# A change to a kernel

A Trainium2 kernel in raw Bass. Each change is traced through the code before it is run; then its result is given, and at the end why.

## The inputs

From the reference program:

~~~python
kernel_name = 'mk_seq_postln_d1_jaxref_r4_5cb9ad'
_drawn_inputs = setup_inputs
def setup_inputs(seed: int=0):
    np.random.seed(seed)
    _w = jnp.asarray
    def _L0_attn_setup():
        import jax, jax.numpy as jnp
        import numpy as np
        B, S, E, H = (2, 512, 256, 16)
        D = E // H
        key = jax.random.key(seed)
        ks = jax.random.split(key, 8)
        hidden_states = jax.random.normal(ks[0], (B, S, E), dtype=jnp.float32)
        Wq = jax.random.normal(ks[1], (E, E), dtype=jnp.float32) * 0.02
        Wk = jax.random.normal(ks[2], (E, E), dtype=jnp.float32) * 0.02
        Wv = jax.random.normal(ks[3], (E, E), dtype=jnp.float32) * 0.02
        bq = jnp.zeros((E,), jnp.float32)
        bk = jnp.zeros((E,), jnp.float32)
        bv = jnp.zeros((E,), jnp.float32)
        eye = jnp.eye(E, dtype=jnp.float32)
        Wfq = eye + jax.random.normal(ks[4], (E, E), dtype=jnp.float32) * 0.02
        Wfk = eye + jax.random.normal(ks[5], (E, E), dtype=jnp.float32) * 0.02
        bfq = jnp.zeros((E,), jnp.float32)
        bfk = jnp.zeros((E,), jnp.float32)
        return dict(hidden_states=hidden_states, Wq=Wq, bq=bq, Wk=Wk, bk=bk, Wv=Wv, bv=bv, Wfq=Wfq, bfq=bfq, Wfk=Wfk, bfk=bfk)
    _L0_attn_in = _L0_attn_setup()
    def _L0_ffn_setup():
        import jax, jax.numpy as jnp
        import numpy as np
        B, S, D, T = (4, 1024, 256, 8)
        key = jax.random.key(seed)
        k1, k2, k3, k4 = jax.random.split(key, 4)
        x = jax.random.normal(k1, (B, S, D), dtype=jnp.float32)
        tile_sigs = jax.random.normal(k2, (T, D), dtype=jnp.float32)
        bound = 1.0 / np.sqrt(D)
        W = jax.random.uniform(k3, (T, D, D), minval=-bound, maxval=bound, dtype=jnp.float32)
        b = jax.random.uniform(k4, (T, D), minval=-bound, maxval=bound, dtype=jnp.float32)
        return {'x': x, 'tile_sigs': tile_sigs, 'W': W, 'b': b}
    _L0_ffn_in = _L0_ffn_setup()
    _d = {'L0_attn_hidden_states': _L0_attn_in['hidden_states'], 'L0_attn_Wq': _L0_attn_in['Wq'], 'L0_attn_bq': _L0_attn_in['bq'], 'L0_attn_Wk': _L0_attn_in['Wk'], 'L0_attn_bk': _L0_attn_in['bk'], 'L0_attn_Wv': _L0_attn_in['Wv'], 'L0_attn_bv': _L0_attn_in['bv'], 'L0_attn_Wfq': _L0_attn_in['Wfq'], 'L0_attn_bfq': _L0_attn_in['bfq'], 'L0_attn_Wfk': _L0_attn_in['Wfk'], 'L0_attn_bfk': _L0_attn_in['bfk'], 'L0_ffn_tile_sigs': _L0_ffn_in['tile_sigs'], 'L0_ffn_W': _L0_ffn_in['W'], 'L0_ffn_b': _L0_ffn_in['b']}
    _x0 = _d['L0_attn_hidden_states']
    _d['L0_attn_hidden_states'] = jax.random.normal(jax.random.fold_in(jax.random.key(seed), 1), (4, 1024, 256), dtype=_x0.dtype)
    del _x0
    return _d
def setup_inputs(seed=0):
    import zlib
    import numpy as np
    out = dict(_drawn_inputs(seed))
    spreads = {'L0_attn_bq': (0.0, 0.8),
     'L0_attn_bk': (0.0, 0.723),
     'L0_attn_bv': (0.0, 0.1),
     'L0_attn_bfq': (0.0, 0.414),
     'L0_attn_bfk': (0.0, 0.8)}
    factors = {'L0_attn_Wq': 3.13, 'L0_attn_Wfq': 3.15}
    for name, (base, spread) in spreads.items():
        noise = np.random.default_rng([zlib.crc32(name.encode()), seed]).standard_normal(out[name].shape)
        drawn = base * np.exp(spread * noise) if base else spread * noise
        out[name] = jnp.asarray(drawn.astype(out[name].dtype))
    for name, factor in factors.items():
        out[name] = (out[name] * factor).astype(out[name].dtype)
    return out
~~~

## The kernel

This version passes the check below. Parts that the changes do not touch are left out, as marked.

~~~python
from contextlib import ExitStack
import concourse.bass as bass
from concourse import mybir
F32 = mybir.dt.float32
F32R = mybir.dt.float32r
F16 = mybir.dt.float16
I32 = mybir.dt.int32
ALU = mybir.AluOpType
ACT = mybir.ActivationFunctionType
AX = mybir.AxisListType.X
P = 128
HEADS = 16
# ... lines 13 to 53 stand in the diff
        out.setdefault(slot_of(i) + lag, []).append(i)
    return out
def build(nc, x, xT, Wq, Wk, WfqT, WfkT, WvT, bq, bk, bv, bfq, bfk, sigsT, W, b, out):
    N, E = x.shape
    X = W.shape[0]
    BATCHES = 4
    assert NT == N // P == BATCHES * BATCH and E == 2 * P
    assert EXPERT_TILES == (N + X * (P - 1)) // P == sum(ROW_TILES)
    for cut, first, count in zip(CUTS[:-1], PHASE_FIRST, ROW_TILES):
        assert first + count <= (cut * P - X * (P - P // P) + X - 1) // P
    HW = E // HEADS
    HH = HEADS // 2
    KVW = P + HH
# ... lines 67 to 78 stand in the diff
            return ctx.enter_context(nc.sbuf_tensor(name, shape, dt))
        def sem(name):
            return ctx.enter_context(nc.semaphore(name))
        def sems(name, n):
            return [sem(f"{name}{i}") for i in range(n)]
        x_sb = sb("x_sb", [P, X_RING, E])
        xT_sb = sb("xT_sb", [P, 2, 2, CHUNK * P])
# ... lines 86 to 93 stand in the diff
        bv_row = sb("bv_row", [P, E])
        w_raw = sb("w_raw", [P, 4, 2, E])
        b_col = sb("b_col", [P, 2, 2])
        b_wide = sb("b_wide", [P, 2, 2, P])
        bf_row = sb("bf_row", [P, 2, E])
        ident = sb("ident", [P, P])
        head_mask = sb("head_mask", [P, HH])
        before = sb("before", [P, P], F16)
# ... lines 102 to 108 left out
        iota_i = sb("iota_i", [P, 2 * X], I32)
        iota_j = sb("iota_j", [P, MOST], I32)
        j_f = sb("j_f", [P, MOST])
# ... lines 112 to 119 stand in the diff
        ekn = sb("ekn", [P, E_RING, E])
        esum = sb("esum", [P, 2, E])
        gT_sb = sb("gT_sb", [P, 2, E])
        ksum = sb("ksum", [P, 2])
# ... lines 124 to 130 stand in the diff
        stats = sb("stats", [P, NT, 6])
        mv = sb("mv", [P, NT, 2])
        lnv = sb("lnv", [P, NT])
        rstd = sb("rstd", [P, NT])
        nmr = sb("nmr", [P, NT])
        x1 = sb("x1", [P, NT, ROW])
# ... lines 137 to 153 left out
        skipped = sb("skipped", [P, MOST, X])
        off_f = sb("off_f", [P, MOST])
# ... lines 156 to 162 stand in the diff
        xs_id = sb("xs_id", [P, EXPERT_TILES], I32)
        xsT = sb("xsT", [P, 4, 2, P])
        yc = sb("yc", [P, Y_RING, E])
        c_stats = sb("c_stats", [P, EXPERT_TILES, 6])
        c_mv = sb("c_mv", [P, EXPERT_TILES, 2])
        c_lnv = sb("c_lnv", [P, EXPERT_TILES])
        c_rstd = sb("c_rstd", [P, EXPERT_TILES])
        c_nmr = sb("c_nmr", [P, EXPERT_TILES])
        o_sb = sb("o_sb", [P, Y_RING, E])
        assert X ** WORD <= 1 << 24
        low = [ctx.enter_context(nc.psum_tensor(f"bank{i}", [P, 512], F32)) for i in range(3)]
        pair_banks = ctx.enter_context(nc.psum_tensor("pair_banks", [P, 2, 512], F32))
# ... lines 175 to 181 stand in the diff
        score_ps = bank[6][:, 0:GROUP_MOST * X].rearrange("p (t e) -> p t e", t=GROUP_MOST)
        rank_ps = bank[6][:, GROUP_MOST * X:2 * GROUP_MOST * X].rearrange("p (t e) -> p t e", t=GROUP_MOST)
        count_ps = bank[6][:, 2 * GROUP_MOST * X:2 * GROUP_MOST * X + X]
# ... lines 185 to 195 stand in the diff
        def f_ps(n):
            return bank[f_bank(n)][:, 0:E]
        def xsT_ps(n):
            return bank[xsT_bank(n)][:, 0:E].rearrange("p (c t) -> p c t", c=2)
        wk_loaded, wq_loaded, wv_loaded = sem("wk_loaded"), sem("wq_loaded"), sem("wv_loaded")
# ... lines 201 to 203 left out
        b_widened, fold_ready, fold_high, fold_saved = sem("b_widened"), sem("fold_ready"), sem("fold_high"), sem("fold_saved")
        xT_loaded, x_loaded = sems("xT_loaded", 2), sems("x_loaded", X_RING // CHUNK)
        xTs_high, xTs_ready = sem("xTs_high"), sem("xTs_ready")
        proj_ready, neg_ready, exp_ready = sem("proj_ready"), sem("neg_ready"), sem("exp_ready")
# ... lines 208 to 210 left out
        eT_ready, eT_saved, ctx_ready = sem("eT_ready"), sem("eT_saved"), sem("ctx_ready")
# ... lines 212 to 218 left out
        rows_stored = sems("rows_stored", len(CUTS))
        count_ready, count_read, table_step = sem("count_ready"), sem("count_read"), sem("table_step")
        row_tab_ready, expert_tab_ready = sem("row_tab_ready"), sem("expert_tab_ready")
        pads_ready, pads_stored = sem("pads_ready"), sem("pads_stored")
        xs_loaded, xs_id_saved = sems("xs_loaded", XS_RING), sem("xs_id_saved")
# ... lines 224 to 226 left out
        out_stored = sems("out_stored", Y_RING)
        CONSTS = 11 + WORD
        def halves(ap):
            return ap.rearrange("(c p) w -> p c w", c=2)
        def in_all(ap):
            return ap.rearrange("(o w) -> o w", o=1).to_broadcast([P, ap.shape[0]])
        def pair_of(p):
            return slice(2 * p, 2 * p + 2)
        def ring_pair(p, ring):
            return slice(2 * p % ring, 2 * p % ring + 2)
        def esums(t):
            return t // BATCH * (BATCH - 1) + max(t % BATCH, 1)
        def phase_of(cut_list, t):
# ... lines 240 to 262 stand in the diff
        tiles_c, norms_c = at(c_slot, EXPERT_TILES), at(norm_slot, EXPERT_TILES)
        cut_at = {group_slot(g): k for k, g in enumerate(CUT_GROUP)}
        def scatter_slot(t):
            g = max(g for g in range(len(GROUP_SIZES)) if GROUP_FIRST[g] <= t)
            return group_slot(g) + 15 + t - GROUP_FIRST[g]
        scatters = at(scatter_slot, NT)
        block = ctx.enter_context(nc.Block())
        @block.sync
        def _(sp):
            def load_xT(c):
                if c >= 2:
                    sp.wait_ge(xTs_ready, CHUNK * (c - 1))
                sp.dma_start(xT_sb[:, c % 2, :, :], halves(xT[:, c * CHUNK * P:(c + 1) * CHUNK * P])
                             ).then_inc(xT_loaded[c % 2], 16)
            def load_x(c):
                ring = X_RING // CHUNK
                if c >= ring:
                    sp.wait_ge(y_ready, CHUNK // 2 * (c - ring + 1))
                sp.dma_start(x_sb[:, c % ring * CHUNK:c % ring * CHUNK + CHUNK, :],
                             x[c * CHUNK * P:(c + 1) * CHUNK * P, :].rearrange("(t p) e -> p t e", p=P)
                             ).then_inc(x_loaded[c % ring], 16)
# ... lines 284 to 296 stand in the diff
            for c in range(2, NT // CHUNK):
                load_xT(c)
                load_x(c)
                if c == 3:
                    for h in range(2):
                        sp.dma_start(w_sb[:, h, :].rearrange("p (x e) -> p x e", x=X),
                                     W[:, h * P:(h + 1) * P, :].rearrange("x p e -> p x e")).then_inc(wx_loaded, 16)
                if c == 4:
                    sp.dma_start(bias_sb[:, :], in_all(b.rearrange("x e -> (x e)"))).then_inc(wx_loaded, 16)
# ... lines 306 to 308 left out
            for k, (first_n, count) in enumerate(zip(PHASE_FIRST, ROW_TILES)):
                last = k == len(CUTS) - 1
                if last:
                    sp.wait_ge(pads_ready, 1)
                    for e in range(X):
                        end = sp.value_load(pad_tab[0:1, e:e + 1], min_val=0, max_val=FILL)
                        sp.dma_start(rows[bass.ds(end, P), :], filler[:, :]).then_inc(pads_stored, 16)
                sp.wait_ge(row_tab_ready, k + 1)
                for n in range(first_n, first_n + count):
                    if n % GROUP == 0:
                        start = first_rows(n, GROUP)
                    if n == first_n:
                        sp.wait_ge(rows_stored[k], 16 * (CUTS[k] - (CUTS[k - 1] if k else 0)))
                        if last:
                            sp.wait_ge(pads_stored, 16 * X)
                            sp.wait_ge(fill_stored, 16)
                    if n >= XS_RING and n % GROUP == 0:
                        sp.wait_ge(xs_id_saved, n // GROUP - XS_RING // GROUP + 1)
                    sp.dma_start(xs[:, n % XS_RING, :], rows[bass.ds(start[n % GROUP], P), :]
                                 ).then_inc(xs_loaded[n % XS_RING], 16)
            for slot in range(Y_RING):
                sp.wait_ge(out_stored[slot], 16 * len(range(slot, EXPERT_TILES, Y_RING)))
        @block.gpsimd
        def _(pool):
# ... lines 333 to 359 left out
            pool.iota(x1[:, :, E].bitcast(I32), pattern=[[P, NT]], base=0, channel_multiplier=1).then_inc(consts_v, 1)
# ... lines 361 to 363 left out
            def expert_weights(c):
                pool.wait_ge(wx_loaded, 48)
                v = w_sb[:, c, :].rearrange("p (x e) -> p x e", x=X)[:, :, c * P:(c + 1) * P]
                pool.tensor_tensor(v, v, ident[:, None, :].to_broadcast([P, X, P]), ALU.add).then_inc(w_ready, 1)
            def sum_keys(t):
# ... lines 369 to 379 left out
                pool.tensor_tensor(esum[:, b % 2, :], first_in, ekn[:, t % E_RING, :], ALU.add).then_inc(esum_ready, 1)
            def scatter_x1(t):
# ... lines 382 to 384 left out
                pool.indirect_dma_start(
                    out=rows, out_offset=bass.IndirectOffsetOnAxis(ap=row_of[:, t:t + 1], axis=0),
                    in_=x1[:, t, :], in_offset=None, bounds_check=last_row,
                    oob_is_err=False).then_inc(rows_stored[phase_of(CUTS, t)], 16)
            def scatter_out(n):
                pool.wait_ge(xs_id_saved, n // GROUP + 1)
                pool.wait_ge(f_normed, n + 1)
                pool.indirect_dma_start(
                    out=out, out_offset=bass.IndirectOffsetOnAxis(ap=xs_id[:, n:n + 1], axis=0),
# ... lines 394 to 403 stand in the diff
                    scatter_out(n)
        @block.scalar
# ... lines 406 to 417 stand in the diff
                    act.wait_ge(g_done, t - E_RING + 1)
                    act.wait_ge(esum_ready, esums(t - E_RING))
                act.activation(ekn[:, t % E_RING, :], ek[:, t % 2, :], ACT.Copy,
                               scale=rz[:, t % 2:t % 2 + 1]).then_inc(ekn_ready, 1)
            def deviations(p):
                act.wait_ge(mv_ready, p + 1)
                act.activation(lnv[:, pair_of(p)], mv[:, pair_of(p), 1], ACT.Ln, bias=eps[:, 0:1]).then_inc(lnv_ready, 1)
                act.wait_ge(lnv_ready, p + 1)
                act.activation(rstd[:, pair_of(p)], lnv[:, pair_of(p)], ACT.Exp, scale=-0.5).then_inc(rstd_ready, 1)
            def save_x1T(p):
# ... lines 428 to 430 left out
                act.copy(x1T[:, p % 2], x1T_ps).then_inc(x1T_saved, 1)
            def save_gT(b):
                act.wait_ge(g_done, BATCH * (b + 1))
                if b:
                    act.wait_ge(kv_ready, b)
                act.copy(gT_sb[:, :, :], gT_ps).then_inc(gT_saved, 1)
            def normalise(t):
# ... lines 438 to 454 stand in the diff
                    act.wait_ge(f_ready, n - 3)
                act.copy(xsT[:, n % 4], xsT_ps(n)).then_inc(xsT_saved, 1)
                if ends_group(n):
                    first_n, last_n = group_of(n)[0], group_of(n)[-1]
                    act.copy(xs_id[:, group_cols(n)],
                             xs[:, first_n % XS_RING:last_n % XS_RING + 1, E].bitcast(I32)).then_inc(xs_id_saved, 1)
            def expert_deviations(n):
                cols = group_cols(n)
                act.wait_ge(f_mv, n // GROUP + 1)
                act.activation(c_lnv[:, cols], c_mv[:, cols, 1], ACT.Ln, bias=eps[:, 0:1]).then_inc(f_lnv, 1)
                act.wait_ge(f_lnv, n // GROUP + 1)
                act.activation(c_rstd[:, cols], c_lnv[:, cols], ACT.Exp, scale=-0.5).then_inc(f_rstd, 1)
            def normalise_expert(n):
                slot = n % Y_RING
                act.wait_ge(f_nmr, n // GROUP + 1)
                if n >= Y_RING:
                    act.wait_ge(out_stored[slot], 16 * (n // Y_RING))
                act.activation(o_sb[:, slot, :], yc[:, slot, :], ACT.Identity, scale=c_rstd[:, n:n + 1],
# ... lines 473 to 482 stand in the diff
                    save_x1T(p)
                for b in kvs.get(S + 1, ()):
                    save_gT(b)
# ... lines 486 to 496 stand in the diff
                    normalise_expert(n)
        @block.vector
        def _(dve):
# ... lines 500 to 506 stand in the diff
                dve.wait_ge(fold_high, i + 1)
                dve.tensor_tensor(wc[:, 1], fold, wc[:, 0], ALU.subtract).then_inc(fold_saved, 1)
                dve.wait_ge(fold_ready, 2 * i + 2)
                dve.tensor_tensor(row[:, :], fold_row_ps, bf_row[:, i], ALU.add).then_inc(fold_saved, 1)
# ... lines 511 to 523 left out
            def split(t):
                part = xT_sb[:, t // CHUNK % 2, :, t % CHUNK * P:(t % CHUNK + 1) * P]
# ... lines 526 to 547 stand in the diff
            def key_values(b):
                dve.wait_ge(kv_ready, b + 1)
                if b >= 2:
                    dve.wait_ge(ctx_ready, BATCH * (b - 1))
# ... lines 552 to 555 left out
                for h in range(2):
                    dve.scalar_tensor_tensor(out=kv_tmp[:, h, :], in0=bv_row[:, h * P:(h + 1) * P],
                                             scalar=ksum[:, h:h + 1], in1=kv_ps[:, h, :],
                                             op0=ALU.mult, op1=ALU.add).then_inc(kv_biased, 1)
# ... lines 560 to 567 left out
            def denominators(p):
                dve.wait_ge(ctx_ready, 2 * p + 2)
                dve.reciprocal(rden[:, p % 2], ctx_pair[:, :, :, P:KVW]).then_inc(rden_ready, 1)
# ... lines 571 to 576 left out
            def add_tokens(p):
                dve.wait_ge(ctxn_ready, p + 1)
                if 2 * p >= Y_RING:
                    dve.wait_ge(x1_ready, 2 * p + 2 - Y_RING)
                dve.tensor_tensor(y[:, ring_pair(p, Y_RING), :], ctxn[:, p % 2], x_sb[:, ring_pair(p, X_RING), :],
                                  ALU.add).then_inc(y_ready, 1)
            def statistics(t):
                dve.wait_ge(y_ready, t // 2 + 1)
                dve.bn_stats(stats[:, t, :], y[:, t % Y_RING, :]).then_inc(stats_ready, 1)
            def moments(p):
                dve.wait_ge(stats_ready, 2 * p + 2)
                dve.bn_aggr(mv[:, 2 * p, :], stats[:, 2 * p, :])
                dve.bn_aggr(mv[:, 2 * p + 1, :], stats[:, 2 * p + 1, :]).then_inc(mv_ready, 1)
            def shifts(p):
                dve.wait_ge(rstd_ready, p + 1)
                dve.scalar_tensor_tensor(out=nmr[:, pair_of(p)], in0=mv[:, pair_of(p), 0], scalar=-1.0,
                                         in1=rstd[:, pair_of(p)], op0=ALU.mult, op1=ALU.mult).then_inc(nmr_ready, 1)
            def route(g):
                size, hot = GROUP_SIZES[g], onehot[:, g % 2, 1:1 + GROUP_SIZES[g], :]
                dve.wait_ge(scored, (GROUP_FIRST[g] + size) // 2)
# ... lines 597 to 615 left out
            def place(g):
# ... lines 617 to 619 left out
                with nc.allow_low_precision(reason="whole numbers below 2048 are exact"):
                    dve.tensor_reduce(onehot[:, 1 - g % 2, 0, :],
                                      onehot[:, g % 2, 0:1 + size, :].rearrange("p t x -> p x t"),
                                      AX, ALU.add).then_inc(carry_ready, 1)
                yield
                dve.wait_ge(at_row_ready, g + 1)
                with nc.allow_low_precision(reason="row numbers are whole"):
                    dve.tensor_reduce(row_of[:, GROUP_FIRST[g]:GROUP_FIRST[g] + size], at_row[:, 0:size, :],
                                      AX, ALU.add).then_inc(row_ready, 1)
# ... lines 629 to 634 left out
            def tables(k):
                J, first_n, last = ROW_TILES[k], PHASE_FIRST[k], k == len(CUTS) - 1
                words = -(-J // WORD)
# ... lines 638 to 681 left out
                step(dve.scalar_tensor_tensor(out=packed[:, 0:whole].rearrange("p (k i) -> p k i", i=WORD),
                                              in0=exp_f[:, 0:whole].rearrange("p (k i) -> p k i", i=WORD),
                                              scalar=float(X - 1),
                                              in1=place_value[:, None, :].to_broadcast([P, words, WORD]),
                                              op0=ALU.min, op1=ALU.mult))
                yield
                stepped()
                step(dve.tensor_reduce(packed_f[:, 0:words], packed[:, 0:whole].rearrange("p (k i) -> p k i", i=WORD),
# ... lines 690 to 696 stand in the diff
                    yield
                    stepped()
                    step(dve.tensor_tensor(taken[:, :], taken[:, :], used[:, :], ALU.add))
# ... lines 700 to 704 left out
            def add_bias(n, word):
                dve.wait_ge(f_ready, n + 1)
                if n >= Y_RING:
                    dve.wait_ge(f_normed, n - Y_RING + 1)
                dve.tensor_tensor(yc[:, n % Y_RING, :], f_ps(n), bias_sb[:, expert_columns(word, n)],
                                  ALU.add).then_inc(f_biased, 1)
            def expert_shifts(n):
                cols = group_cols(n)
                dve.wait_ge(f_rstd, n // GROUP + 1)
                dve.scalar_tensor_tensor(out=c_nmr[:, cols], in0=c_mv[:, cols, 0], scalar=-1.0,
                                         in1=c_rstd[:, cols], op0=ALU.mult, op1=ALU.mult).then_inc(f_nmr, 1)
            def expert_statistics(n):
                dve.wait_ge(f_biased, n + 1)
                dve.bn_stats(c_stats[:, n, :], yc[:, n % Y_RING, :]).then_inc(f_stats, 1)
            def expert_moments(n):
                for i in group_of(n):
                    dve.wait_ge(f_stats, i + 1)
                    last = dve.bn_aggr(c_mv[:, i, :], c_stats[:, i, :])
                last.then_inc(f_mv, 1)
# ... lines 724 to 731 stand in the diff
                    routing = route(g)
                for g in groups.get(S - 14, ()):
                    routing = place(g)
                if S - 16 in cut_at:
# ... lines 736 to 742 stand in the diff
                for p in pairs.get(S - 4, ()):
                    denominators(p)
                next(routing, None)
                for p in pairs.get(S - 4, ()):
# ... lines 747 to 787 stand in the diff
        @block.tensor
        def _(pe):
            def fold(i, loaded):
                pe.wait_ge(loaded, 64)
                for c in range(2):
                    for m in range(2):
                        last = pe.matmul(fold_ps[:, c * E:(c + 1) * E], w_raw[:, 2 * i, m, c * P:(c + 1) * P],
                                         w_raw[:, 2 * i + 1, m, :], start=(m == 0), stop=(m == 1))
                last.then_inc(fold_ready, 1)
                pe.wait_ge(b_widened, i + 1)
                for m in range(2):
                    last = pe.matmul(fold_row_ps, b_wide[:, i, m, :], w_raw[:, 2 * i + 1, m, :],
                                     start=(m == 0), stop=(m == 1))
                last.then_inc(fold_ready, 1)
            def keep_warm(count):
# ... lines 803 to 820 stand in the diff
                if t % CHUNK == 0:
                    ring = X_RING // CHUNK
# ... lines 823 to 827 left out
                for c in range(2):
                    last = pe.matmul(gT_ps[:, c, :], x_sb[:, t % X_RING, c * P:(c + 1) * P], ekn[:, t % E_RING, :],
                                     start=(k == 0 and c == 0), stop=(k == BATCH - 1), skip_group_check=True)
                last.then_inc(g_done, 1)
            def key_values(b):
# ... lines 833 to 839 left out
                pe.wait_ge(esum_ready, (b + 1) * (BATCH - 1))
                for h in range(2):
                    last = pe.matmul(ksum_ps[:, h:h + 1], esum[:, b % 2, h * P:(h + 1) * P], one_col[:, :],
# ... lines 843 to 849 stand in the diff
                    last = pe.transpose(eT_ps[:, c, :], eq[:, t % E_RING, c * P:(c + 1) * P], ident[:, :])
                last.then_inc(eT_ready, 1)
            def contexts(t):
                pe.wait_ge(eT_saved, t + 1)
                if t >= 2:
                    pe.wait_ge(ctxn_ready, t // 2)
# ... lines 856 to 862 stand in the diff
                pe.wait_ge(x1_ready, 2 * p + 2)
                if p:
                    pe.wait_ge(x1T_saved, p)
                for t in range(2):
                    for c in range(2):
                        last = pe.transpose(x1T_ps[:, t, c, :], x1[:, 2 * p + t, c * P:(c + 1) * P], ident[:, :])
                last.then_inc(x1T_ready, 1)
            def scores(p):
# ... lines 871 to 879 left out
                for t in range(2):
                    for c in range(2):
                        last = pe.matmul(score_ps[:, 2 * p + t - GROUP_FIRST[g], :], x1T[:, p % 2, t, c, :],
                                         sign[:, c, :], start=(c == 0), stop=(c == 1))
                last.then_inc(scored, 1)
# ... lines 885 to 904 left out
            def expert_transposes(n):
                pe.wait_ge(xs_loaded[n % XS_RING], 16 * (n // XS_RING + 1))
# ... lines 907 to 911 left out
                elif xsT_bank(n) == 2:
                    pe.wait_ge(eT_saved, NT)
                else:
                    pe.wait_ge(ctxn_ready, PAIRS)
                for c in range(2):
                    last = pe.transpose(xsT_ps(n)[:, c, :], xs[:, n % XS_RING, c * P:(c + 1) * P], ident[:, :])
                last.then_inc(xsT_ready, 1)
            def expert_products(n, word):
                pe.wait_ge(xsT_saved, n + 1)
                m = last_in_bank(f_bank, n)
# ... lines 922 to 928 stand in the diff
                    last = pe.matmul(f_ps(n), xsT[:, n % 4, c, :], w_sb[:, c, expert_columns(word, n)],
                                     start=(c == 0), stop=(c == 1))
                last.then_inc(f_ready, 1)
            pe.wait_ge(ones_ready, 1)
# ... lines 933 to 948 stand in the diff
                for p in pairs.get(S - 11, ()):
                    scores(p)
                for b in kvs.get(S, ()):
                    key_values(b)
                for g in groups.get(S - 13, ()):
# ... lines 954 to 967 stand in the diff
    import numpy as np
    import concourse.bacc as bacc
    from concourse.bass_utils import run_bass_kernel_spmd
    a = {k.split("_", 2)[2]: np.asarray(v) for k, v in inputs.items()}
    B, S, E = a["hidden_states"].shape
# ... lines 973 to 989 left out
~~~

## The check

Each version is built for the chip and then run in the instruction-level simulator with its race detector on. The run must end, and the outputs must be finite and agree with the reference within bounds. A version can fail by a data race, a semaphore race, a deadlock, NaN or inf, wrong values, a read of memory that it has not written, or a refusal by the build. The simulator fills memory that was never written with NaN and refuses most reads of bytes that still belong to an earlier tile. The race detector takes semaphore waits and drains, with what follows from them, as order. Queue order serves between TensorE's matmuls and transposes, except in the row-tile case below; on another engine it does not order a compute instruction's write after an earlier compute instruction's read, whatever the distance. It also counts as data races, when nothing orders them, two engines on one PSUM bank and 32-partition quadrant, reads included; two matmuls from different row tiles of one tiling mode into one bank and quadrant; and two Pool instructions in which different Q7 cores both read or both write the same 16 partitions, the cores being counted from each operand's start partition. A wait on an engine's compute instruction covers its earlier compute instructions. Most reads of SBUF or PSUM bytes last written under another tensor's name are refused, padding included.

## Change 1, to the kernel above

~~~diff
--- before.py
+++ after.py
@@ -13,41 +13,48 @@
 EPS = 1e-5
 BATCH = 8
 CHUNK = 4
-def key_slot(t):
-    return t if t <= BATCH else 2 * t - BATCH
-def query_slot(t):
-    return 2 * t + BATCH + 1
+NT = 32
+def front_slot(t):
+    return 2 * t
 def pair_slot(p):
-    return query_slot(2 * p + 1)
-NT = 32
-FRONTS = sorted([(key_slot(t), "k", t) for t in range(NT)] + [(query_slot(t), "q", t) for t in range(NT)])
-FRONT_AT = {slot: (i, kind, t) for i, (slot, kind, t) in enumerate(FRONTS)}
-LAST_FRONT_OF_BANK = {}
-for _i, (_slot, _kind, _t) in enumerate(FRONTS):
-    LAST_FRONT_OF_BANK[_slot % 2] = _i
+    return 4 * p + 20
+def ctx_slot(t):
+    return pair_slot(t // 2) + (1 if t % 2 == 0 else 3)
 def kv_slot(b):
-    return key_slot(BATCH * b + BATCH - 1) + 4
+    return front_slot(BATCH * b + BATCH - 1) + 5
 def g_slot(t):
     b = t // BATCH
-    return max(key_slot(t) + 2, kv_slot(b - 1) + 2 if b else 0)
+    return max(front_slot(t) + 3, kv_slot(b - 1) + 2 if b else 0)
 GROUP_SIZES = [8, 4, 4, 4, 4, 4, 4]
 GROUP_FIRST = [sum(GROUP_SIZES[:g]) for g in range(len(GROUP_SIZES))]
 GROUP_MOST = max(GROUP_SIZES)
 def group_slot(g):
     return pair_slot((GROUP_FIRST[g] + GROUP_SIZES[g]) // 2 - 1)
-CUTS = [16, 24, 32]
-ROW_TILES = [8, 8, 23]
-PHASE_FIRST = [0, 8, 16]
+CUTS = [16, 24, 28, 32]
+ROW_TILES = [8, 8, 4, 19]
+PHASE_FIRST = [sum(ROW_TILES[:k]) for k in range(len(CUTS))]
+WORD = 8
+WORD_FIRST = [sum(-(-c // WORD) for c in ROW_TILES[:k]) for k in range(len(CUTS) + 1)]
 EXPERT_TILES = 39
-CUT_GROUP = [GROUP_FIRST.index(c) - 1 if c < NT else len(GROUP_SIZES) - 1 for c in CUTS]
-EARLY = PHASE_FIRST[-1]
-EARLY_SLOT = 64
-LATE_SLOT = 98
-SLOTS = 136
+GROUP = 4
+CUT_GROUP = [max(g for g in range(len(GROUP_SIZES)) if GROUP_FIRST[g] < c) for c in CUTS]
+EARLY_SLOT = 72
+PACED = 12
+SLOTS = 150
 def c_slot(n):
-    return EARLY_SLOT + 2 * n if n < EARLY else LATE_SLOT + n - EARLY
+    return EARLY_SLOT + 2 * n if n < PACED else EARLY_SLOT + 2 * PACED + n - PACED
+def group_of(n):
+    return range(n - n % GROUP, min(n - n % GROUP + GROUP, EXPERT_TILES))
+def ends_group(n):
+    return n == group_of(n)[-1]
+def group_cols(n):
+    return slice(group_of(n)[0], group_of(n)[-1] + 1)
+NORM_SLOTS = []
+for _n in range(EXPERT_TILES):
+    _slot = c_slot(group_of(_n)[-1]) + 7 + (_n % GROUP) * (2 if _n < PACED else 1)
+    NORM_SLOTS.append(max([_slot] + [other + 1 for other in NORM_SLOTS[-1:]]))
 def norm_slot(n):
-    return c_slot(n) + (11 if n < EARLY else 8)
+    return NORM_SLOTS[n]
 def at(slot_of, count, lag=0):
     out = {}
     for i in range(count):
@@ -67,12 +74,10 @@
     ROW = E + 8
     REGION = N + P
     FILL = X * REGION
-    WORD = 8
-    WORDS = -(-EXPERT_TILES // WORD)
+    WORDS = WORD_FIRST[-1]
     MOST = 24
     PAIRS = NT // 2
-    XT_RING, X_RING, E_RING, Y_RING, XS_RING = 11, 16, 4, 8, 8
-    GROUP = 4
+    XT_RING, X_RING, E_RING, ET_RING, Y_RING, XS_RING = 4, 16, 4, 11, 8, 8
     rows = nc.dram_tensor("routed_rows", (FILL + P, ROW), F32, kind="Internal").ap()
     with ExitStack() as ctx:
         def sb(name, shape, dt=F32):
@@ -86,8 +91,7 @@
         xTs = sb("xTs", [P, XT_RING, 2, 2, P], F32R)
         w_sb = sb("w_sb", [P, 2, X * E])
         bias_sb = sb("bias_sb", [P, X * E])
-        wkc = sb("wkc", [P, 2, 2, E], F32R)
-        wqc = sb("wqc", [P, 2, 2, E], F32R)
+        wkq = sb("wkq", [P, 2, 2, 2, E], F32R)
         wvT_sb = sb("wvT_sb", [P, 2, E])
         bk_row = sb("bk_row", [P, E])
         bq_row = sb("bq_row", [P, E])
@@ -112,8 +116,8 @@
         falling = sb("falling", [P, GROUP_MOST, X])
         place_value = sb("place_value", [P, WORD])
         filler = sb("filler", [P, ROW])
-        neg_s = sb("neg_s", [P, 3, E])
-        neg_max = sb("neg_max", [P, 3])
+        neg_s = sb("neg_s", [P, 3, 2, E])
+        neg_max = sb("neg_max", [P, 3, 2])
         ek = sb("ek", [P, 2, E])
         zsum = sb("zsum", [P, 2])
         rz = sb("rz", [P, 2])
@@ -124,7 +128,7 @@
         kv_tmp = sb("kv_tmp", [P, 2, P])
         kvd = sb("kvd", [P, 2, 2, KVW])
         eq = sb("eq", [P, E_RING, E])
-        eT_sb = sb("eT_sb", [P, E_RING, 2, P])
+        eT_sb = sb("eT_sb", [P, ET_RING, 2, P])
         rden = sb("rden", [P, 2, 2, 2, HH])
         ctxn = sb("ctxn", [P, 2, 2, E])
         y = sb("y", [P, Y_RING, E])
@@ -156,7 +160,7 @@
         exp_f = sb("exp_f", [P, MOST])
         packed = sb("packed", [P, MOST])
         packed_f = sb("packed_f", [P, MOST // WORD])
-        row_tab = sb("row_tab", [P, WORDS * WORD], I32)
+        row_tab = sb("row_tab", [P, EXPERT_TILES + WORD], I32)
         expert_tab = sb("expert_tab", [P, WORDS], I32)
         pad_tab = sb("pad_tab", [P, X], I32)
         xs = sb("xs", [P, XS_RING, ROW])
@@ -175,7 +179,7 @@
         high = [ctx.enter_context(nc.psum_tensor(f"bank{i}", [P, 512], F32)) for i in range(5, 8)]
         bank = low + [pair_banks[:, i, :] for i in range(2)] + high
         fold_ps, fold_row_ps = bank[2][:, :], bank[6][:, 0:E]
-        proj_ps = [bank[0][:, 0:E], bank[1][:, 0:E]]
+        proj_ps = [bank[i][:, :].rearrange("p (k e) -> p k e", k=2) for i in range(2)]
         eT_ps = bank[2][:, 0:E].rearrange("p (c t) -> p c t", c=2)
         ctx_pair = pair_banks[:, :, 0:2 * KVW].rearrange("p t (h e) -> p t h e", h=2)
         x1T_ps = bank[5][:, :].rearrange("p (t c n) -> p t c n", t=2, c=2)
@@ -185,11 +189,10 @@
         gT_ps = bank[7][:, :].rearrange("p (c e) -> p c e", c=2)
         kv_ps = bank[7][:, 0:E].rearrange("p (h e) -> p h e", h=2)
         ksum_ps = bank[7][:, E:E + 2]
-        F_BANKS, XST_BANKS = (0, 1, 3), (7, 2, 4)
         def f_bank(n):
-            return F_BANKS[0] if n < EARLY else F_BANKS[n % 3]
+            return n % 2 if n < PHASE_FIRST[-1] else (0, 1, 3)[n % 3]
         def xsT_bank(n):
-            return XST_BANKS[0] if n < EARLY else XST_BANKS[n % 3]
+            return (2, 7)[n % 2] if n < PHASE_FIRST[-1] else (2, 7, 4)[n % 3]
         def last_in_bank(bank_of, n):
             same = [m for m in range(n) if bank_of(m) == bank_of(n)]
             return same[-1] if same else None
@@ -240,23 +243,20 @@
             return min(k for k, cut in enumerate(cut_list) if t < cut)
         def expert_phase(n):
             return max(k for k, first_n in enumerate(PHASE_FIRST) if first_n <= n)
-        def group_of(n):
-            return range(n - n % GROUP, min(n - n % GROUP + GROUP, EXPERT_TILES))
-        def ends_group(n):
-            return n == group_of(n)[-1]
-        def group_cols(n):
-            return slice(group_of(n)[0], group_of(n)[-1] + 1)
+        def starts_word(n):
+            return (n - PHASE_FIRST[expert_phase(n)]) % WORD == 0
         def load_experts(engine, n):
-            engine.wait_ge(expert_tab_ready, expert_phase(n) + 1)
-            return engine.value_load(expert_tab[0:1, n // WORD:n // WORD + 1], min_val=0, max_val=X ** WORD - 1)
+            k = expert_phase(n)
+            engine.wait_ge(expert_tab_ready, k + 1)
+            w = WORD_FIRST[k] + (n - PHASE_FIRST[k]) // WORD
+            return engine.value_load(expert_tab[0:1, w:w + 1], min_val=0, max_val=X ** WORD - 1)
         def expert_columns(word, n):
-            bits = X.bit_length() - 1
-            return bass.ds(((word >> (bits * (n % WORD))) & (X - 1)) * E, E)
-        def before_in(front):
-            slot = FRONTS[front][0]
-            return [i for i in range(front) if FRONTS[i][0] % 2 == slot % 2][-1:]
-        splits = at(key_slot, NT, -2)
-        queries, keys = at(query_slot, NT), at(key_slot, NT)
+            bits, i = X.bit_length() - 1, (n - PHASE_FIRST[expert_phase(n)]) % WORD
+            return bass.ds(((word >> (bits * i)) & (X - 1)) * E, E)
+        def projected(t):
+            return t + 2 if t else 1
+        splits = at(front_slot, NT, -2)
+        fronts, ctxs = at(front_slot, NT), at(ctx_slot, NT)
         pairs = at(pair_slot, PAIRS)
         groups = at(group_slot, len(GROUP_SIZES))
         gs, kvs = at(g_slot, NT), at(kv_slot, BATCHES)
@@ -284,13 +284,11 @@
             sp.dma_start(w_raw[:, 0], halves(Wk)).then_inc(wk_loaded, 16)
             sp.dma_start(w_raw[:, 1], halves(WfkT)).then_inc(wk_loaded, 16)
             load_xT(0)
+            sp.dma_start(w_raw[:, 2], halves(Wq)).then_inc(wq_loaded, 16)
+            sp.dma_start(w_raw[:, 3], halves(WfqT)).then_inc(wq_loaded, 16)
             load_x(0)
             load_xT(1)
             load_x(1)
-            sp.dma_start(w_raw[:, 2], halves(Wq)).then_inc(wq_loaded, 16)
-            sp.dma_start(w_raw[:, 3], halves(WfqT)).then_inc(wq_loaded, 16)
-            sp.dma_start(b_col[:, 1], bq).then_inc(wq_loaded, 16)
-            sp.dma_start(bf_row[:, 1], in_all(bfq)).then_inc(wq_loaded, 16)
             sp.dma_start(sigs[:, :, :], halves(sigsT)).then_inc(sigs_loaded, 16)
             sp.dma_start(wvT_sb[:, :, :], halves(WvT)).then_inc(wv_loaded, 16)
             sp.dma_start(bv_row[:, :], in_all(bv)).then_inc(wv_loaded, 16)
@@ -394,10 +392,10 @@
                     in_=o_sb[:, n % Y_RING, :], in_offset=None, bounds_check=last_token,
                     oob_is_err=False).then_inc(out_stored[n % Y_RING], 16)
             for S in range(SLOTS):
-                for t in keys.get(S - 2, ()):
+                for t in fronts.get(S - 3, ()):
                     sum_keys(t)
-                if S in (33, 35):
-                    expert_weights((S - 33) // 2)
+                if S in (36, 38):
+                    expert_weights((S - 36) // 2)
                 for t in scatters.get(S, ()):
                     scatter_x1(t)
                 for n in norms_c.get(S, ()):
@@ -406,12 +404,14 @@
         def _(act):
             act.dma_start(b_col[:, 0], bk).then_inc(wk_loaded, 16)
             act.dma_start(bf_row[:, 0], in_all(bfk)).then_inc(wk_loaded, 16)
+            act.dma_start(b_col[:, 1], bq).then_inc(wq_loaded, 16)
+            act.dma_start(bf_row[:, 1], in_all(bfq)).then_inc(wq_loaded, 16)
             act.preload_act_table_set("natural_log_exp_and_others")
             def save_eT(t):
                 act.wait_ge(eT_ready, t + 1)
-                if t >= E_RING:
-                    act.wait_ge(ctx_ready, t - E_RING + 1)
-                act.copy(eT_sb[:, t % E_RING], eT_ps).then_inc(eT_saved, 1)
+                if t >= ET_RING:
+                    act.wait_ge(ctx_ready, t - ET_RING + 1)
+                act.copy(eT_sb[:, t % ET_RING], eT_ps).then_inc(eT_saved, 1)
             def scale_keys(t):
                 act.wait_ge(rz_ready, t + 1)
                 if t >= E_RING:
@@ -438,17 +438,16 @@
                 act.wait_ge(nmr_ready, t // 2 + 1)
                 act.activation(x1[:, t, 0:E], y[:, t % Y_RING, :], ACT.Identity, scale=rstd[:, t:t + 1],
                                bias=nmr[:, t:t + 1]).then_inc(x1_ready, 1)
-            def exponents(i, kind, t):
-                act.wait_ge(neg_ready, i + 1)
-                if kind == "k":
-                    act.activation(ek[:, t % 2, :], neg_s[:, i % 3, :], ACT.Exp, scale=-1.0,
-                                   bias=neg_max[:, i % 3:i % 3 + 1],
-                                   accum_out=zsum[:, t % 2:t % 2 + 1]).then_inc(exp_ready, 1)
-                else:
-                    if t >= E_RING:
-                        act.wait_ge(eT_ready, t - E_RING + 1)
-                    act.activation(eq[:, t % E_RING, :], neg_s[:, i % 3, :], ACT.Exp, scale=-1.0,
-                                   bias=neg_max[:, i % 3:i % 3 + 1]).then_inc(exp_ready, 1)
+            def key_exponents(t):
+                act.wait_ge(neg_ready, 2 * t + 1)
+                act.activation(ek[:, t % 2, :], neg_s[:, t % 3, 0, :], ACT.Exp, scale=-1.0,
+                               bias=neg_max[:, t % 3, 0:1], accum_out=zsum[:, t % 2:t % 2 + 1]).then_inc(exp_ready, 1)
+            def query_exponents(t):
+                act.wait_ge(neg_ready, 2 * t + 2)
+                if t >= E_RING:
+                    act.wait_ge(eT_ready, t - E_RING + 1)
+                act.activation(eq[:, t % E_RING, :], neg_s[:, t % 3, 1, :], ACT.Exp, scale=-1.0,
+                               bias=neg_max[:, t % 3, 1:2]).then_inc(exp_ready, 1)
             def save_xsT(n):
                 act.wait_ge(xsT_ready, n + 1)
                 if n >= 4:
@@ -473,10 +472,10 @@
                                bias=c_nmr[:, n:n + 1]).then_inc(f_normed, 1)
             act.wait_ge(consts_v, 7)
             for S in range(SLOTS):
-                for t in queries.get(S - 2, ()):
+                for t in fronts.get(S - 1, ()):
+                    scale_keys(t)
+                for t in fronts.get(S - 3, ()):
                     save_eT(t)
-                for t in keys.get(S - 1, ()):
-                    scale_keys(t)
                 for p in pairs.get(S - 7, ()):
                     deviations(p)
                 for p in pairs.get(S - 10, ()):
@@ -486,11 +485,12 @@
                 for p in pairs.get(S - 8, ()):
                     normalise(2 * p)
                     normalise(2 * p + 1)
-                if S in FRONT_AT:
-                    exponents(*FRONT_AT[S])
-                for n in tiles_c.get(S, ()):
+                for t in fronts.get(S, ()):
+                    key_exponents(t)
+                    query_exponents(t)
+                for n in tiles_c.get(S - 1, ()):
                     save_xsT(n)
-                for n in tiles_c.get(S - 4, ()):
+                for n in tiles_c.get(S - 5, ()):
                     if ends_group(n):
                         expert_deviations(n)
                 for n in norms_c.get(S, ()):
@@ -500,7 +500,8 @@
             def widen(i, loaded):
                 dve.wait_ge(loaded, 64)
                 dve.tensor_copy(b_wide[:, i], b_col[:, i, :, None].to_broadcast([P, 2, P])).then_inc(b_widened, 1)
-            def save_fold(i, wc, row):
+            def save_fold(i, row):
+                wc = wkq[:, :, :, i, :]
                 fold = fold_ps.rearrange("p (c f) -> p c f", c=2)
                 dve.wait_ge(fold_ready, 2 * i + 1)
                 dve.tensor_copy(wc[:, 0], fold).then_inc(fold_high, 1)
@@ -526,22 +527,20 @@
                 if t % CHUNK == 0:
                     dve.wait_ge(xT_loaded[t // CHUNK % 2], 16 * (t // CHUNK // 2 + 1))
                 if t >= XT_RING:
-                    dve.wait_ge(proj_ready, FRONT_AT[query_slot(t - XT_RING)][0] + 1)
+                    dve.wait_ge(proj_ready, t - XT_RING + 2)
                 dve.tensor_copy(xTs[:, t % XT_RING, 0], part).then_inc(xTs_high, 1)
                 dve.wait_ge(xTs_high, t + 1)
                 dve.tensor_tensor(xTs[:, t % XT_RING, 1], part, xTs[:, t % XT_RING, 0],
                                   ALU.subtract).then_inc(xTs_ready, 1)
-            def maximum(i, kind, t):
-                dve.wait_ge(proj_ready, i + 1)
-                if i >= 3:
-                    dve.wait_ge(exp_ready, i - 2)
-                if t == 0:
-                    dve.wait_ge(fold_saved, 2 if kind == "k" else 4)
-                row = bk_row if kind == "k" else bq_row
-                dve.tensor_tensor_reduce(neg_s[:, i % 3, :], proj_ps[FRONTS[i][0] % 2], row[:, :], -1.0, 3.0e38,
-                                         ALU.add, ALU.min, neg_max[:, i % 3:i % 3 + 1]).then_inc(neg_ready, 1)
+            def maximum(t, i):
+                dve.wait_ge(proj_ready, projected(t) + (1 if i and not t else 0))
+                if t >= 3:
+                    dve.wait_ge(exp_ready, 2 * (t - 3) + 2)
+                dve.tensor_tensor_reduce(neg_s[:, t % 3, i, :], proj_ps[t % 2][:, i, :], (bk_row, bq_row)[i][:, :],
+                                         -1.0, 3.0e38, ALU.add, ALU.min,
+                                         neg_max[:, t % 3, i:i + 1]).then_inc(neg_ready, 1)
             def key_scale(t):
-                dve.wait_ge(exp_ready, FRONT_AT[key_slot(t)][0] + 1)
+                dve.wait_ge(exp_ready, 2 * t + 1)
                 if t >= 2:
                     dve.wait_ge(ekn_ready, t - 1)
                 dve.reciprocal(rz[:, t % 2:t % 2 + 1], zsum[:, t % 2:t % 2 + 1]).then_inc(rz_ready, 1)
@@ -690,7 +689,7 @@
                                        AX, ALU.add))
                 yield
                 stepped()
-                dve.tensor_copy(expert_tab[:, first_n // WORD:first_n // WORD + words],
+                dve.tensor_copy(expert_tab[:, WORD_FIRST[k]:WORD_FIRST[k] + words],
                                 packed_f[:, 0:words]).then_inc(expert_tab_ready, 1)
                 if not last:
                     step(dve.tensor_scalar(used[:, :], tile_end[:, :], float(J), None, ALU.min))
@@ -724,8 +723,13 @@
             dve.wait_ge(consts_v, 7)
             widen(0, wk_loaded)
             split(0)
+            save_fold(0, bk_row)
+            dve.wait_ge(fold_saved, 2)
+            maximum(0, 0)
+            widen(1, wq_loaded)
             split(1)
-            save_fold(0, wkc, bk_row)
+            save_fold(1, bq_row)
+            dve.wait_ge(fold_saved, 4)
             routing, table, word = iter(()), iter(()), None
             for S in range(SLOTS):
                 for g in groups.get(S - 12, ()):
@@ -736,7 +740,7 @@
                     table = tables(cut_at[S - 16])
                 for p in pairs.get(S - 7, ()):
                     shifts(p)
-                for t in keys.get(S - 1, ()):
+                for t in fronts.get(S - 1, ()):
                     key_scale(t)
                 for b in kvs.get(S - 1, ()):
                     key_values(b)
@@ -747,41 +751,39 @@
                     divide(p)
                 next(routing, None)
                 next(table, None)
-                if S in FRONT_AT:
-                    maximum(*FRONT_AT[S])
-                next(routing, None)
                 for p in pairs.get(S - 5, ()):
                     add_tokens(p)
-                next(table, None)
+                next(routing, None)
                 for p in pairs.get(S - 6, ()):
                     statistics(2 * p)
                     statistics(2 * p + 1)
+                next(table, None)
                 next(routing, None)
+                for t in fronts.get(S, ()):
+                    if t:
+                        maximum(t, 0)
+                    maximum(t, 1)
+                next(routing, None)
+                for p in pairs.get(S - 6, ()):
+                    moments(p)
                 for t in splits.get(S, ()):
                     if t >= 2:
                         split(t)
-                for p in pairs.get(S - 6, ()):
-                    moments(p)
-                next(routing, None)
                 next(table, None)
-                if S == 2:
-                    widen(1, wq_loaded)
-                if S == 4:
-                    save_fold(1, wqc, bq_row)
-                if S == 5:
+                if S == 1:
                     signs()
                     tables_start()
                 if S - 16 == group_slot(CUT_GROUP[-1]):
                     for _ in table:
                         pass
-                for n in tiles_c.get(S - 2, ()):
-                    if n % WORD == 0:
+                for n in tiles_c.get(S - 6, ()):
+                    if ends_group(n):
+                        expert_shifts(n)
+                for n in tiles_c.get(S - 3, ()):
+                    if starts_word(n):
                         word = load_experts(dve, n)
                     add_bias(n, word)
                 for n in tiles_c.get(S - 4, ()):
-                    if ends_group(n):
-                        expert_shifts(n)
-                for n in tiles_c.get(S - 3, ()):
                     expert_statistics(n)
                     if ends_group(n):
                         expert_moments(n)
@@ -803,18 +805,14 @@
                 for _ in range(count):
                     pe.matmul(bank[2][:, :], ones[:, :], ones[:, None, :].to_broadcast([P, 4, P]),
                               start=True, stop=True)
-            def project(i, kind, t):
-                weights = wkc if kind == "k" else wqc
-                if kind == "k":
-                    pe.wait_ge(xTs_ready, t + 1)
-                elif t == 0:
-                    pe.wait_ge(fold_saved, 4)
-                for j in before_in(i):
-                    pe.wait_ge(neg_ready, j + 1)
+            def project(t, part):
+                pe.wait_ge(xTs_ready, t + 1)
+                if t >= 2:
+                    pe.wait_ge(neg_ready, 2 * (t - 2) + 2)
                 for xi, wi in ((0, 0), (0, 1), (1, 0)):
                     for c in range(2):
-                        last = pe.matmul(proj_ps[FRONTS[i][0] % 2], xTs[:, t % XT_RING, xi, c, :],
-                                         weights[:, wi, c, :], start=(xi + wi + c == 0), stop=((xi, c) == (1, 1)))
+                        last = pe.matmul(proj_ps[t % 2][:, part, :], xTs[:, t % XT_RING, xi, c, :],
+                                         wkq[:, wi, c, part, :], start=(xi + wi + c == 0), stop=((xi, c) == (1, 1)))
                 last.then_inc(proj_ready, 1)
             def key_products(t):
                 b, k = divmod(t, BATCH)
@@ -843,7 +841,7 @@
                                      start=True, stop=True)
                 last.then_inc(kv_ready, 1)
             def query_transposes(t):
-                pe.wait_ge(exp_ready, FRONT_AT[query_slot(t)][0] + 1)
+                pe.wait_ge(exp_ready, 2 * t + 2)
                 if t:
                     pe.wait_ge(eT_saved, t)
                 for c in range(2):
@@ -856,7 +854,7 @@
                 if t % BATCH == 0:
                     pe.wait_ge(kvd_ready, 3 * (t // BATCH + 1))
                 for h in range(2):
-                    last = pe.matmul(ctx_pair[:, t % 2, h, :], eT_sb[:, t % E_RING, h, :],
+                    last = pe.matmul(ctx_pair[:, t % 2, h, :], eT_sb[:, t % ET_RING, h, :],
                                      kvd[:, t // BATCH % 2, h, :], start=True, stop=True)
                 last.then_inc(ctx_ready, 1)
             def token_transposes(p):
@@ -922,7 +920,7 @@
                 if m is not None:
                     pe.wait_ge(f_biased, m + 1)
                 elif f_bank(n) < 2:
-                    pe.wait_ge(neg_ready, LAST_FRONT_OF_BANK[f_bank(n)] + 1)
+                    pe.wait_ge(neg_ready, 2 * NT)
                 else:
                     pe.wait_ge(ctxn_ready, PAIRS)
                 for c in range(2):
@@ -933,16 +931,23 @@
             keep_warm(9)
             fold(0, wk_loaded)
             pe.wait_ge(fold_saved, 1)
+            project(0, 0)
+            pe.wait_ge(fold_saved, 2)
+            fold(1, wq_loaded)
+            pe.wait_ge(fold_saved, 4)
+            pe.wait_ge(neg_ready, 1)
+            project(0, 1)
             pe.wait_ge(consts_v, 7)
             word = None
             for S in range(SLOTS):
-                if S in FRONT_AT:
-                    project(*FRONT_AT[S])
+                for t in fronts.get(S, ()):
+                    if t:
+                        project(t, slice(0, 2))
                 for t in gs.get(S, ()):
                     key_products(t)
-                for t in queries.get(S - 2, ()):
+                for t in fronts.get(S - 3, ()):
                     query_transposes(t)
-                for t in queries.get(S - 3, ()):
+                for t in ctxs.get(S, ()):
                     contexts(t)
                 for p in pairs.get(S - 9, ()):
                     token_transposes(p)
@@ -954,14 +959,12 @@
                     ranks(g)
                 if S - 15 in cut_at:
                     counts(cut_at[S - 15])
-                if S == 3:
-                    fold(1, wq_loaded)
                 for n in tiles_c.get(S, ()):
                     if n == 0:
                         pe.wait_ge(w_ready, 2)
                     expert_transposes(n)
                 for n in tiles_c.get(S - 2, ()):
-                    if n % WORD == 0:
+                    if starts_word(n):
                         word = load_experts(pe, n)
                     expert_products(n, word)
 def kernel(**inputs):
~~~

### Trace

1. Hunks in diff order.
- Schedule: `front_slot(t) = 2t` replaces the key and query slots; `pair_slot(p) = 4p + 20`; new `ctx_slot`; `kv_slot`, `g_slot`, cuts, phases, `c_slot`, `norm_slot` are changed.
- Rings: `XT_RING` 11 to 4, new `ET_RING` 11.
- Buffers: `wkq` replaces `wkc`/`wqc`; `neg_s`, `neg_max`, `eT_sb`, `row_tab` are resized.
- PSUM: `proj_ps` uses whole banks 0 and 1; `f_bank` and `xsT_bank` maps are changed.
- Helpers: `starts_word`, `load_experts`, `expert_columns`, `projected`.
- sync and scalar: query weight DMAs move; `b_col[:, 1]` and `bf_row[:, 1]` go to the scalar queue.
- gpsimd: `sum_keys` lag is 3 and the expert weight slots are 36 and 38.
- scalar: `save_eT` ring, separate key and query exponents, new slot lags and order.
- vector: `save_fold`, `split`, `maximum`, `key_scale`, startup order, slot order.
- tensor: joint `project`, `contexts` in `ctxs`, fold 1 in the startup.

2. Constants. `ROW_TILES` sums to 8+8+4+19 = 39, and (4096 + 8*127)//128 = 39. The phase assertion covers cuts 16, 24, 28: (128*cut - 1009)//128 gives 8, 16, 20, against phase ends 8, 16, 20. Each holds. `CUT_GROUP` becomes [2, 4, 5, 6]. The last phase has 3 words, so `whole` can reach 24, equal to `MOST`. These build.

3. Space and operands. `xTs` shrinks by 7*2*2*128*4 = 14336 bytes per partition; `eT_sb` grows by 7168 and `neg_s` by 3072. The total falls. The joint product writes `proj_ps[t % 2][:, 0:2, :]`, 512 fp32, exactly one bank; the Trainium skill's PSUM page allows one bank per matmul. The moving slice `wkq[:, wi, c, 0:2, :]` has 512 contiguous elements. Legal.

4. Startup. Does the new order close a cycle? PE: fold 0, wait `fold_saved` 1, `project(0, 0)`, wait 2, fold 1, wait 4, `neg_ready` 1, `project(0, 1)`. DVE: widen 0, split 0, save_fold 0, `maximum(0, 0)`, widen 1, split 1, save_fold 1. `project(0, 0)` needs `xTs_ready` 1 and `fold_saved` 1, both from DVE work before `maximum(0, 0)`. Fold 1 needs `b_widened` 2, issued after `maximum(0, 0)`, which needs `fold_saved` 2 and `proj_ready` 1. `wq_loaded` gets two DMAs from sync and two from scalar, 64 in all. It runs through.

5. Bank 0 at tile 0. `project(0, 1)` starts a group in the bank that holds part 0. `pe.wait_ge(neg_ready, 1)` puts it after the DVE read, so neither a collision nor a lost value remains. fold 1 overwrites bank 2 and bank 6 after `fold_saved` 2, which follows the DVE reads of both.

6. Counters. `proj_ready` is 1, 2 after tile 0 and t+2 after tile t; `projected(t)` matches. `neg_ready` is 2t+2 after both maxima of t, and `project(t)` waits `2 * (t - 2) + 2`, the previous user of its bank. `split(t)` waits `t - XT_RING + 2`, for t=4 the value 2, which is `project(0, 1)`. `maximum(3, 0)` waits `exp_ready` 2, both readers of `neg_s[:, 0]`. All agree.

7. Could `key_exponents(t)` overwrite `ek[:, t % 2, :]` before `scale_keys(t-2)` has read it? ACT queue order does not serve for this. `key_scale(t-1)`, DVE slot 2t-1, waits `exp_ready` 2t-1, which is `key_exponents(t-1)` at ACT slot 2t-2, behind `scale_keys(t-2)` at slot 2t-3. `maximum(t, 0)` follows in DVE's queue and releases `key_exponents(t)`. The wait covers the read.

8. Contexts and the `eT_sb` ring. `ctx_slot(t)` is 2t+21. `save_eT(t)` at ACT slot 2t+3 waits for `contexts(t-11)`, PE slot 2t-1, earlier. `contexts(2p+2)` at 4p+25 waits `ctxn_ready` p+1, from the `divide(p)` at DVE slot 4p+24. Slots point backward here.

9. Slots order each engine separately, so waits inside one slot need the order of the blocks within it. Parity has changed: fronts are even, pairs are now even, so lag 1 and lag 7 both fall in odd slots. Do key scaling and pair deviations meet in one slot? `pairs.get(S - 7)` with p=0 gives S = 27. `fronts.get(S - 1)` at S=27 gives 26 = 2t, t = 13. They meet.

10. ACT at slot 27, in code order: `for t in fronts.get(S - 1, ()): scale_keys(t)`, then `save_eT` of t=12, then `for p in pairs.get(S - 7, ()): deviations(p)`. `scale_keys(13)` begins with `act.wait_ge(rz_ready, t + 1)`, so 14. Nothing behind it on ACT runs before that wait clears.

11. DVE at slot 27: `for p in pairs.get(S - 7, ()): shifts(p)`, then `for t in fronts.get(S - 1, ()): key_scale(t)`. `shifts(0)` begins with `dve.wait_ge(rstd_ready, p + 1)`, so 1. `rstd_ready` is incremented only in `deviations`, and `deviations(0)` is the first, in ACT slot 27 behind `scale_keys(13)`. The fourteenth `rz_ready` increment is `key_scale(13)`, in DVE slot 27 behind `shifts(0)`.

12. Thus ACT waits for `key_scale(13)`, DVE waits for `deviations(0)`, and each stands behind the other's waiter. Could another instruction supply either count? `key_scale(0..12)` supplies 13, not 14; no `deviations` comes in a slot before 27, since the smallest pair slot is 20. Queues are in order on both engines. The cycle does not depend on timing.

13. The old schedule as a check: `pair_slot` was 4p+11, so lag 7 gave 4p+18, even, while keys past tile 8 had slot 2t-8 and lag 1 gave an odd slot. `shifts` and `key_scale` never shared a slot, so the unchanged block order was harmless there. This confirms that the parity change causes the meeting.

14. Remaining places. SP interleaves `load_x(4)` (waits `y_ready` 2, DVE slot 29) with `load_xT(5)`, needed by `split(20)` at slot 38; no cycle. Expert bank 2 waits `eT_saved` 32, ACT slot 65, before PE slot 72. The wait for bank 7 is in lines left out. All of this lies beyond slot 27 anyway.

15. Weighing: startup, counters, banks and rings close by printed waits. The slot-27 cycle is certain on every schedule and is met before any expert work. The forecast is a hang with ACT at `rz_ready` 14 and DVE at `rstd_ready` 1.

Verdict before the run: it deadlocks (chance of passing: 3 in 100).

### Result

The version deadlocked.

~~~text
DeadlockException: Deadlock detected!
simulate(): machine quiescent with 15 timeline(s) still parked — deadlock:
  Core 0: ACT waits for DVE, DVE waits for ACT.
  Core 0: ACT is stuck at I-1277 (EventSemaphore, just before kernel.py:420): rz_ready (Sem128) is 13 and must be >= 14. DVE I-2187 (Reciprocal, kernel.py:546) would add 1, but comes 2 instructions after I-2184, where DVE is stuck; 18 more instructions would add to it.
  Core 0: DVE is stuck at I-2184 (TensorScalarPtr, kernel.py:591): rstd_ready (Sem146) is 0 and must be >= 1. ACT I-1285 (Activation, kernel.py:426) would add 1, but comes 5 instructions after I-1277, where ACT is stuck; 15 more instructions would add to it.
  Core 0: SP is stuck at I-74 (DMACopy, kernel.py:281): y_ready (Sem142) is 1 and must be >= 2. DVE I-2206 (TensorTensor, kernel.py:580) would add 1, but comes 15 instructions after I-2184, where DVE is stuck; 14 more instructions would add to it.
  Core 0: PL is stuck at I-864 (TensorTensor, kernel.py:378): ekn_ready (Sem129) is 13 and must be >= 14. ACT I-1278 (Activation, kernel.py:420) would add 1, but comes 1 instruction after I-1277, where ACT is stuck; 18 more instructions would add to it.
  Core 0: PE is stuck
~~~

## Trying a fix

Steps 10 to 12 found it: ACT at rz_ready 13 of 14 is `scale_keys(13)`, DVE at rstd_ready 0 of 1 is `shifts(0)`. `key_scale` must go first. Likewise `expert_moments(19)` must precede `add_bias(20)`, which waits for `normalise_expert(12)` behind `expert_deviations(19)`.

~~~diff
--- before.py
+++ after.py
@@ -739,8 +739,8 @@
                 if S - 16 in cut_at:
                     table = tables(cut_at[S - 16])
+                for t in fronts.get(S - 1, ()):
+                    key_scale(t)
                 for p in pairs.get(S - 7, ()):
                     shifts(p)
-                for t in fronts.get(S - 1, ()):
-                    key_scale(t)
                 for b in kvs.get(S - 1, ()):
                     key_values(b)
@@ -780,12 +780,12 @@
                     if ends_group(n):
                         expert_shifts(n)
+                for n in tiles_c.get(S - 4, ()):
+                    expert_statistics(n)
+                    if ends_group(n):
+                        expert_moments(n)
                 for n in tiles_c.get(S - 3, ()):
                     if starts_word(n):
                         word = load_experts(dve, n)
                     add_bias(n, word)
-                for n in tiles_c.get(S - 4, ()):
-                    expert_statistics(n)
-                    if ends_group(n):
-                        expert_moments(n)
         @block.tensor
         def _(pe):
~~~

`key_scale(13)` needs only slot 26 exponents, so ACT reaches `deviations(0)`. Later, DVE slot 107 gives `f_mv` 5 before `add_bias(20)` waits for `f_normed` 13, due in ACT slot 108. Tiles 23, 27, 31 and 35 follow the same order. No count or space changes. The remaining risk is the left-out steps of `tables`, which get only eight slots between cuts 24, 28 and 32. A pass is likely. Chance of passing: 77 in 100.

The patched version passed the check.

The run ended with outputs within bounds, though not on a chip; neither swap ran alone. The patch cures the fault and keeps the schedule. It gives up only the old DVE block order.

`key_scale(13)` does not need "only slot 26 exponents": it also waits for `ekn_ready` 12, from ACT slot 23. Neither order "must" change on DVE: ACT could run `deviations` before `scale_keys`, and `normalise_expert` before `expert_deviations`.

## Why change 1 failed

The rule: an engine's waits clear in program order, so two engines hang when each issues its wait ahead of the increment that the other needs. The Trainium skill's PSUM page gives the basis, strict FIFO queues on ScalarE and VectorE. Before the change, differing slot parity kept the two pairs of blocks apart.

The second fault follows the same rule, through the ring of 8 in `yc`. Before the change, the late `norm_slot` was `c_slot(n) + 8`, so a ring entry was released two slots before `add_bias` needed it. Now the release comes one slot after its waiter, in the slot of the deviations that need the moments behind that waiter.

A chip would hang on these unsatisfiable waits too.

The trace in hindsight. Steps 9 to 12 decided it, by the true cause; slots, tiles and semaphore counts recount correctly. The message also bears out step 14's `y_ready` 2 on SP.

Step 15 says too much in "banks and rings close by printed waits": step 14 itself says that the wait for bank 7 is left out, and the ring `yc` does not close. Step 8 rests on a left-out line for the `ctxn_ready` increment.

Step 14 looked only at PSUM banks in the expert slots and missed the later cycle of `add_bias(20)` and `expert_deviations(19)`. The first run stopped before those slots. The patched version ran through them, but with that order already mended, so no run showed this cycle; it stands on the printed lines.

To carry over. When a change moves software-pipeline slots, list which lagged blocks now share a slot on two FIFO engines that wait on each other, and compare the order of those blocks on both. Repeat it for the tail, where a ring's release may be scheduled later than its waiter.
